# A change to a kernel

A Trainium2 kernel in raw Bass. Each change is traced through the code before it is run; then its result is given, and at the end why.

## The inputs

From the reference program:

~~~python
kernel_name = 'mk_adaln_d1_jaxref_r4_f7cf9a'
~~~

The reference program's inputs, by name, type and shape:

~~~text
L0_attn_x: float32 [4, 1024, 512]
L0_attn_ln1_g: float32 [512]
L0_attn_ln1_b: float32 [512]
L0_attn_ln2_g: float32 [512]
L0_attn_ln2_b: float32 [512]
L0_attn_tm_w: float32 [512]
L0_attn_tm_u: float32 [512]
L0_attn_tm_mu_r: float32 [512]
L0_attn_tm_mu_k: float32 [512]
L0_attn_tm_mu_v: float32 [512]
L0_attn_tm_Wr: float32 [512, 512]
L0_attn_tm_Wk: float32 [512, 512]
L0_attn_tm_Wv: float32 [512, 512]
L0_attn_tm_Wout: float32 [512, 512]
L0_attn_cm_mu_r: float32 [512]
L0_attn_cm_mu_k: float32 [512]
L0_attn_cm_Wr: float32 [512, 512]
L0_attn_cm_Wk: float32 [512, 512]
L0_attn_cm_Wv: float32 [512, 512]
L0_ffn_Wr: float32 [8, 512]
L0_ffn_Wg: float32 [8, 352, 512]
L0_ffn_Wu: float32 [8, 352, 512]
L0_ffn_Wd: float32 [8, 512, 352]
L0_ffn_Wsg: float32 [704, 512]
L0_ffn_Wsu: float32 [704, 512]
L0_ffn_Wsd: float32 [512, 704]
L0_c: float32 [4, 512]
L0_wmod: float32 [512, 3072]
~~~

## The kernel

This version passes the check below. Parts that the changes do not touch are left out, as marked.

~~~python
import math
from contextlib import ExitStack
import concourse.bass as bass
from concourse import mybir
ALU = mybir.AluOpType
ACT = mybir.ActivationFunctionType
AX = mybir.AxisListType
F32 = mybir.dt.float32
F32R = mybir.dt.float32r
I32 = mybir.dt.int32
P = 128
D = 512
C = D // P
B, T = 4, 1024
N = B * T
NT = N // P
TPB = T // P
EPS = 1e-5
E = 8
# ... lines 20 to 27 left out
NJ = NPAIR + NSINGLE
FU = 15
SPLIT = 19
# ... lines 31 to 36 left out
XS_ROWS = E * REGION + SPARE
GROUPS = [(0, 8), (8, 8), (16, 8), (24, 4), (28, 4)]
GT = max(size for _, size in GROUPS)
# ... lines 40 to 46 left out
        self.sem = sem
        self.at = {name: i + 1 for i, name in enumerate(names)}
    def done(self, n, name):
        return self.sem, n * len(self.at) + self.at[name]
# ... lines 51 to 53 left out
    def done(self, n, name):
        return self.sem_of[name], n + 1
class Tile:
    def __init__(self, pair, offset, count, first=0):
        self.pair, self.offset, self.count, self.first = pair, offset, count, first
# ... lines 59 to 75 left out
assert sum(is_single(j) for j in range(NJ)) == NSINGLE and not is_single(NJ - 1)
EARLY0 = 2 * FU
ROUTED0 = 2 * SPLIT
# ... lines 79 to 168 left out
    done = -lead
# ... lines 170 to 173 left out
        done = max(done, CHANNEL_UP_TO[n])
# ... lines 175 to 212 left out
def build(nc, io, out):
# ... lines 214 to 217 left out
    mod_d = scratch("mod_rows", [B, 6 * D])
# ... lines 219 to 223 left out
    xs_d = scratch("expert_in_rows", [XS_ROWS, D])
    ys_d = scratch("expert_out_rows", [NU * P, D])
    ctx = ExitStack()
    with ctx:
        def sem(name):
            return ctx.enter_context(nc.semaphore(name))
        def pair_of_sems(name):
            return [sem(f"{name}{p}") for p in range(2)]
        def steps(name, *names):
            return Steps(sem(name), *names)
        def flat(ap):
            return ap.rearrange("p a b -> p (a b)")
# ... lines 236 to 243 left out
        row_of_tile = tables.put("row_of_tile", [P, NJ], I32)
# ... lines 245 to 257 left out
        single_from = after_vecs.put("single_from", [P, 1, E])
# ... lines 259 to 277 left out
        first = w1_shelf
# ... lines 279 to 312 left out
        second = Shelf(nc, w1_at)
# ... lines 314 to 332 left out
        second.at = max(second.at, w1_at + 8 * 4 * C * D + 4 * (2 * D + D + 8 * D))
# ... lines 334 to 354 left out
        assert second.at <= route_at
        routing = Shelf(nc, route_at)
        slots = routing.put("slots", [P, 2, NT], I32)
        w1 = routing.put("w1", [P, NT, 1])
        w2 = routing.put("w2", [P, NT, 1])
        route = {name: routing.put("route_" + name, [P, GT, E]) for name in ("iota", "ex", "sc", "oh1", "oh2")}
        slot_f = Shelf(nc, routing.at - 2 * 4 * GT * E).put("slot_f", [P, 2 * NT, 1])
        out_slots = Shelf(nc, routing.at - 4 * GT * E).put("out_slots", [P, 2, NT], I32)
        assert GT * E == 2 * NT
# ... lines 364 to 367 left out
        region = routing.put("region", [P, 1, E])
# ... lines 369 to 371 left out
        assert routing.at <= kept_at
# ... lines 373 to 377 left out
        assert made.at <= sc_at + 4 * 2 * D
# ... lines 379 to 386 left out
        mod3 = third.put("mod3", [P, B, D])
        y_rows = third.put("y_rows", [P, 2, D])
        assert third.at <= w1_at
# ... lines 390 to 392 left out
        assert fourth.at <= route_at
        temp = Shelf(nc, w2_at + 4 * RAW)
        count = {name: temp.put("count_" + name, [P, 1, E]) for name in ("total", "padded", "even", "paired", "single", "pair_end", "single_end")}
# ... lines 396 to 404 left out
        row_f = temp.put("row_f", [P, NJ, 1])
        assert temp.at <= w2_at + 4 * (2 * RAW - D)
# ... lines 407 to 419 left out
        mod_t_in = pair_of_sems("mod_t_in")
        gb_in = sem("gb_in")
        x_in = pair_of_sems("x_in")
        h_out = pair_of_sems("h_out")
        hin_in = pair_of_sems("hin_in")
        x2_out = pair_of_sems("x2_out")
        x2_in = pair_of_sems("x2_in")
        x2r_in = pair_of_sems("x2r_in")
        xr_in = pair_of_sems("xr_in")
        xres_out = pair_of_sems("xres_out")
        h3_out = pair_of_sems("h3_out")
# ... lines 431 to 433 left out
        rs_in = sem("rs_in")
        rs_out = sem("rs_out")
        fb_in = pair_of_sems("fb_in")
        zero_out = sem("zero_out")
        raw_gu_in = pair_of_sems("raw_gu_in")
        raw_dn_in = pair_of_sems("raw_dn_in")
        mod3_in = sem("mod3_in")
        sx_in = pair_of_sems("sx_in")
        sr_in = pair_of_sems("sr_in")
        sc_in = pair_of_sems("sc_in")
        sc_out = pair_of_sems("sc_out")
        sc_last_in = pair_of_sems("sc_last_in")
        sc_last_out = sem("sc_last_out")
        pad_out = sem("pad_out")
        tail_out = sem("tail_out")
        ex_in = pair_of_sems("ex_in")
        ys_out = pair_of_sems("ys_out")
        y1_in = pair_of_sems("y1_in")
        y2_in = pair_of_sems("y2_in")
        final_out = pair_of_sems("final_out")
# ... lines 454 to 490 left out
        tk_pe = steps("tk_pe", "turned", "cv")
# ... lines 492 to 508 left out
        pads_zero = sem("pads_zero")
        dn_pad = sem("dn_pad")
        raw_pad = sem("raw_pad")
        hid_pad = sem("hid_pad")
        route_vec = sem("route_vec")
        route_exp = sem("route_exp")
        route_pe = sem("route_pe")
        route_done = sem("route_done")
# ... lines 517 to 534 left out
        def shared_halves(part, i):
            if part == "gu":
                return flat(gu_in[i][:]), flat(gu_hi[i][:]), flat(gu_lo[i][:])
            return flat(dn_in[i][:]), flat(dn_hi[i][:]), flat(dn_lo[i][:])
# ... lines 539 to 568 left out
        def mod_t_ready(t):
            batch = t.n // TPB
# ... lines 571 to 573 left out
                eng.wait_ge(h_out[p], 16 * (NT // 2))
        MOD_AT = [1, 2, 7, 8, 9, 14]
        MOD_DONE = MOD_AT[-1]
# ... lines 577 to 582 stand in the diff
        def load_raw_gu(sp, i, gu_rows):
            sp.dma_start(raw[i][:, 0:C * GU], gu_rows).then_inc(raw_gu_in[i], 16)
        def load_raw_dn(sp, i, dn_rows):
# ... lines 586 to 590 left out
        def wait_a2(eng):
            eng.wait_ge(*lg_vec.done(NT - 1, "copied"))
            for p in range(2):
                eng.wait_ge(xres_out[p], 16 * (NT // 2))
                eng.wait_ge(h3_out[p], 16 * (NT // 2))
# ... lines 596 to 601 left out
        def _(sp):
# ... lines 603 to 612 left out
            def store_mod(m):
                sp.wait_ge(mod_vec, MOD_AT[m])
                sp.dma_start(mod_d[:, m * D:(m + 1) * D], mod_rows[m]).then_inc(mod_out, 16)
# ... lines 616 to 628 left out
            for b in range(B):
                sp.dma_start(flat(mod1[:, b]), mod_d[b, 0:2 * D].partition_broadcast(P)).then_inc(mod1_in, 16)
# ... lines 631 to 636 left out
            sp.dma_start(u_bc[:], io["u"].partition_broadcast(P)).then_inc(u_in, 16)
# ... lines 638 to 643 left out
            def load_x(t):
                if t.pair is None and t.n < 3:
                    return
                row = sp.snap(t.n * P) if t.pair is not None else t.n * P
                if t.back(2).real():
                    sp.wait_ge(*lnh_vec.done(t.back(2).n, "scaled"))
                sp.dma_start(x_t[:, t.p, :], x_d[bass.ds(row, P), :]).then_inc(x_in[t.p], 16)
            def store_h(t):
                row = sp.snap(t.n * P) if t.pair is not None else t.n * P
                sp.wait_ge(*lnh_vec.done(t.n, "h"))
                sp.dma_start(h_d[bass.ds(row, P), :], h_t[:, t.p, :]).then_inc(h_out[t.p], 16)
            def spare_rows(t):
                if t.only(1):
                    for first in range(E * REGION, XS_ROWS, P):
                        sp.dma_start(xs_d[first:first + P, :], zero_rows[:]).then_inc(zero_out, 16)
            sp.wait_ge(zeroed, 1)
            def load_hin(t):
                row = sp.snap(t.n * P) if t.pair is not None else t.n * P
# ... lines 662 to 664 left out
                sp.dma_start(hin_t[:, t.p, :], h_d[bass.ds(row, P), :]).then_inc(hin_in[t.p], 16)
            def store_x2(t):
                row = sp.snap(t.n * P) if t.pair is not None else t.n * P
                sp.wait_ge(*x2_vec.done(t.n, "x2"))
                sp.dma_start(x2_d[bass.ds(row, P), :], hin_t[:, t.p, :]).then_inc(x2_out[t.p], 16)
            def load_x2(t):
                row = sp.snap(t.n * P) if t.pair is not None else t.n * P
# ... lines 672 to 674 left out
                sp.dma_start(x2_t[:, t.p, :], x2_d[bass.ds(row, P), :]).then_inc(x2_in[t.p], 16)
# ... lines 676 to 680 left out
            def load_shared_gu(i):
                sp.dma_start(flat(gu_in[i][:]), io["sh_gu"][i]).then_inc(sw_in[i], 16)
# ... lines 683 to 695 left out
            def load_gb(batch):
                sp.dma_start(gb_t[:], mod_d[batch, 5 * D:6 * D].partition_broadcast(P)).then_inc(gb_in, 16)
            def load_shared(t):
# ... lines 699 to 703 left out
                if t.pair is None and t.n == 2 * TPB + LAG + 1:
                    sp.wait_ge(*base_vec.done(TPB - 1, "gated"))
                    load_gb(1)
            def later_x2(t):
                if t.pair is not None or t.n >= 2:
                    load_x2(t)
            def load_mod(t):
                if t.n % TPB:
                    return
                batch = t.n // TPB
                if batch >= 2:
                    sp.wait_ge(*ln3_vec.done((batch - 1) * TPB - 1, "h3"))
                sp.dma_start(mod_t[:, batch % 2].rearrange("p a d -> p (a d)"),
                             mod_d[batch, 2 * D:5 * D].partition_broadcast(P)).then_inc(mod_t_in[batch % 2], 16)
# ... lines 718 to 744 left out
            def store_rs(v):
                if not 0 < v.n < 2 * FU or v.p:
# ... lines 747 to 751 left out
            def load_scattered(n):
                if n == 0:
                    sp.wait_ge(route_ones, 2)
                    sp.wait_ge(route_const, 4)
                if n >= 2:
                    sp.wait_ge(sc_out[n % 2], 32 * (n // 2))
                sp.wait_ge(h3_out[n % 2], 16 * (n // 2) + 16)
                sp.dma_start(sc_rows[:, n % 2, :], h3_d[n * P:(n + 1) * P, :]).then_inc(sc_in[n % 2], 16)
            def load_next_scattered(t):
                for n in scattered_at(t.n + 1):
                    load_scattered(n)
# ... lines 763 to 770 left out
            def time_step_and_gate_up(t):
                time_step(t)
                shared_gate_up(t)
# ... lines 774 to 787 stand in the diff
                    sp.wait_ge(sr_in[order % 2], 16 * (order // 2))
                sp.dma_start(base[:, n, :], xres_d[n * P:(n + 1) * P, :]).then_inc(sr_in[order % 2], 16)
            expert_of = {}
            def load_gu(j):
# ... lines 792 to 798 left out
                load_raw_gu(sp, j % 2, io["ex_gu"][bass.ds(expert_of[j], 1)].rearrange("a p c -> (a p) c"))
            def load_dn(j):
                if j >= 2:
                    sp.wait_ge(*rw_lo_vec.done(j - 2, "dn_lo"))
                if j >= NJ:
                    load_raw_dn(sp, j % 2, io["sh_dn"][j - NJ])
# ... lines 805 to 827 stand in the diff
                j, half = UNIT[ROUTED0 + k].load, UNIT[ROUTED0 + k].half
                column = table_column(j)
                first = sp.value_load(row_of_tile[0:1, column:column + 1], min_val=0,
                                      max_val=XS_ROWS - (P if is_single(j) else R))
                if k >= 2:
                    sp.wait_ge(*x_pe.done(k - 2, "turned"))
                sp.dma_start(ex_x[:, k % 2, :], xs_d[bass.ds(first + half * P, P), :]).then_inc(ex_in[k % 2], 16)
            sp.wait_ge(h3T_out, 16 * NT)
            sp.wait_ge(pad_out, 16 * E)
            for p in range(2):
                sp.wait_ge(sc_out[p], 32 * 13)
            sp.wait_ge(sc_last_out, 32 * (NT - 26))
            for k in range(3):
                load_rows(k)
            sp.wait_ge(rs_out, 16 * FU)
            def load_base(n):
# ... lines 844 to 846 left out
            def routed_step(unit):
                if unit.k + 3 < NU:
                    load_rows(unit.k + 3)
                if unit.begins and unit.load < FU:
                    load_base(unit.load)
                elif unit.begins and SPLIT <= unit.load < NT:
                    load_residual(unit.load)
                for j, part in LO_BEFORE[unit.u] + LO_AFTER[unit.u]:
                    if j + 2 < NJ + 2:
# ... lines 856 to 861 stand in the diff
                sp.wait_ge(*cb_vec.done(q, "out"))
                sp.dma_start(out_d[2 * q * P:2 * (q + 1) * P, :].rearrange("(a p) d -> p a d", p=P),
                             cb_out[:, q % 2]).then_inc(final_out[q % 2], 16)
# ... lines 865 to 871 left out
        def _(pool):
            pool.memset(ident[:], 0.0).then_inc(const_pool, 1)
            pool.iota(keep_i[:].rearrange("p (t c) -> p t c", c=C), [[0, NT // TPB], [1, TPB], [0, C]], base=0,
# ... lines 875 to 926 left out
            def scatter(n):
                pool.wait_ge(route_vec, (group_of(n) + 1) * ROUTE_OPS)
                pool.wait_ge(sc_in[n % 2], 16 * (n // 2) + 16)
                for k in range(2):
                    pool.indirect_dma_start(xs_d, bass.IndirectOffsetOnAxis(ap=slots[:, k, n:n + 1], axis=0),
# ... lines 932 to 935 left out
            def route_consts(t):
# ... lines 937 to 944 left out
                pool.tensor_copy(region[:, 0, :], region_i[:]).then_inc(route_const, 1)
# ... lines 946 to 972 left out
            pool.memset(y_rows[:, 0, :], 0.0).then_inc(pads_zero, 1)
# ... lines 974 to 979 left out
            def scatter_last(n):
                pool.wait_ge(route_vec, (group_of(n) + 1) * ROUTE_OPS)
# ... lines 982 to 992 left out
            for pair in range(NT // 2):
                for k, (rows, arrived) in enumerate(((cb_y1, y1_in), (cb_y2, y2_in))):
                    if pair >= 2:
                        pool.wait_ge(*(cb_vec.done(pair - 2, "both") if k else cb_act.done(pair - 2, "first")))
                    for a in range(2):
                        n = 2 * pair + a
                        pool.indirect_dma_start(rows[:, pair % 2, a, :], None, ys_d,
                                                bass.IndirectOffsetOnAxis(ap=out_slots[:, k, n:n + 1], axis=0)
                                                ).then_inc(arrived[pair % 2], 16)
        @block.scalar
        def _(act):
            act.wait_ge(c_in, 16)
            act.activation(cT[:], cT[:], ACT.Silu).then_inc(silu_c, 1)
            for i, w in enumerate(ORDER):
# ... lines 1007 to 1009 left out
                act.activation(flat(hi[w][:]), staged[i], ACT.Copy).then_inc(wsplit_hi, 1)
# ... lines 1011 to 1034 left out
            def rwhi(t):
# ... lines 1036 to 1038 left out
                act.activation(flat(rw_hi[:]), PS_TR[:], ACT.Copy).then_inc(rw_act.sem, 1)
# ... lines 1040 to 1060 left out
            def k2_of(t):
                if t.back(1).real():
                    act.wait_ge(*tk_pe.done(t.back(1).n, "turned"))
# ... lines 1064 to 1067 left out
            def k2hi(t):
                if t.back(1).real():
                    act.wait_ge(*tk_pe.done(t.back(1).n, "cv"))
                act.wait_ge(*tk_pe.done(t.n, "turned"))
                act.activation(flat(k2_hi[:]), PS_TK[:], ACT.Copy).then_inc(tk_act.sem, 1)
            def h3hi(t):
# ... lines 1074 to 1077 left out
                act.activation(flat(h3_hl[:, 0]), PS_T23[:], ACT.Copy).then_inc(t3_act.sem, 1)
# ... lines 1079 to 1093 left out
            def hidhi(u, follows=True):
# ... lines 1095 to 1097 left out
                act.activation(flat(hid_hi[:]), PS_H[:, 0:FK * P], ACT.Copy).then_inc(u_act.sem, 1)
# ... lines 1099 to 1110 left out
            def first_turned(t):
                if t.pair is None and t.n == LAG - 1:
# ... lines 1113 to 1117 left out
            def silu_of(v):
# ... lines 1119 to 1124 left out
                if v.n == 2 * FU - 1:
                    load_turned(FU + 1)
                else:
                    fused_turned(v.half + 1)
                if v.n == 2 * FU - 3:
                    act.wait_ge(*xh2_vec.done(NT - 1, "xhat"))
                    load_turned(FU)
# ... lines 1132 to 1136 left out
            def route_exp_of(g):
                if g is not None:
                    ex = route["ex"][:, 0:GROUPS[g][1], :]
                    act.wait_ge(route_vec, g * ROUTE_OPS + ROUTE_LESS_MAX)
                    act.activation(ex, ex, ACT.Exp).then_inc(route_exp, 1)
# ... lines 1142 to 1161 left out
            def routed_x_hi(k):
                if k >= 2:
                    act.wait_ge(*u_pe.done(ROUTED0 + k - 2, "up"))
                else:
                    act.wait_ge(*u_pe.done(max(u for u in UNIT if UNIT[u].early and UNIT[u].x_slot == k), "up"))
                act.wait_ge(*x_pe.done(k, "turned"))
                act.activation(flat(ex_x_hi[k % 2]), PS_X[:], ACT.Copy).then_inc(x_act.sem, 1)
            def expert_hi(j, part):
                if part == "gu":
                    act.wait_ge(*u_pe.done(LAST_OF[j - 2], "up"))
                    act.wait_ge(raw_gu_in[j % 2], 16 * (j // 2) + 16)
                    act.activation(flat(gu_hi[j % 2][:]), raw[j % 2][:, 0:C * GU], ACT.Copy).then_inc(rw_hi_act.sem, 1)
                else:
                    act.wait_ge(*u_pe.done(LAST_OF[j - 2], "down"))
                    act.wait_ge(raw_dn_in[j % 2], 32 * (j // 2) + 32)
                    act.activation(flat(dn_hi[j % 2][:]), raw[j % 2][:, C * GU:RAW], ACT.Copy).then_inc(rw_hi_act.sem, 1)
            def store_y(k):
                j, half = UNIT[ROUTED0 + k].load, UNIT[ROUTED0 + k].half
                column = table_column(j)
                first = NPAIR * R + (column - NPAIR) * P if is_single(j) else column * R + half * P
                act.wait_ge(*y_row_vec.done(k, "y"))
                act.dma_start(ys_d[first:first + P, :], y_rows[:, k % 2, :]).then_inc(ys_out[k % 2], 16)
# ... lines 1184 to 1196 stand in the diff
                unit = UNIT[u]
                for piece in HI_FIRST[u]:
                    expert_hi(*piece)
                if unit.k + 1 < NU:
                    routed_x_hi(unit.k + 1)
# ... lines 1202 to 1205 left out
                if unit.k >= NU - 2:
                    act.wait_ge(*u_pe.done(u, "up"))
                    load_turned(SPLIT + unit.k - (NU - 2))
                if unit.k >= 2:
                    store_y(unit.k - 2)
            def first_product(q):
# ... lines 1212 to 1214 left out
                elif q >= 2:
# ... lines 1216 to 1240 left out
        def _(dve):
            def split_lo(i):
                w = ORDER[i]
                dve.wait_ge(wsplit_hi, i + 1)
                dve.tensor_tensor(flat(lo[w][:]), staged[i], flat(hi[w][:]).bitcast(F32),
                                  ALU.subtract).then_inc(wsplit_lo, 1)
            def mod_row(m):
                dve.wait_ge(mod_mm, m + 1)
                step = MOD_AT[m - 1] if m else 0
                if m in (GA, GB):
                    dve.wait_ge(mod_vec, step)
                    dve.tensor_scalar(gate_sign, psum[m][0:B, :], 0.0, 2.0, ALU.is_ge, ALU.mult).then_inc(mod_vec, 1)
                    dve.tensor_scalar(gate_neg, psum[m][0:B, :], -1.0, 0.25, ALU.mult, ALU.max).then_inc(mod_vec, 1)
                    dve.wait_ge(mod_vec, step + 2)
                    dve.tensor_scalar(gate_sign, gate_sign, -1.0, None, ALU.add).then_inc(mod_vec, 1)
                    dve.tensor_tensor(gate_neg, psum[m][0:B, :], gate_neg, ALU.max).then_inc(mod_vec, 1)
                    dve.wait_ge(mod_vec, step + 4)
                    dve.tensor_tensor(mod_rows[m], gate_sign, gate_neg, ALU.mult).then_inc(mod_vec, 1)
                else:
                    dve.tensor_scalar(mod_rows[m], psum[m][0:B, :], 1.0 if m in (CA, CB) else 0.0, None,
# ... lines 1261 to 1274 left out
            dve.wait_ge(mod1_in, 16 * B)
            def split_staged(t):
                if t.pair is None and t.n == 0:
# ... lines 1278 to 1280 left out
            def split_last(t):
                if t.pair is None and t.n == 0:
# ... lines 1283 to 1295 left out
            def scaled(t):
                batch = t.n // TPB
                dve.wait_ge(*lnx_vec.done(t.n, "moments"))
                dve.scalar_tensor_tensor(xh[:], x_t[:, t.p, :], mv1[:, t.p, 0:1],
                                         mod1[:, bass.ds(batch, 1), 1, :].rearrange("p a d -> p (a d)"), ALU.subtract,
                                         ALU.mult).then_inc(lnh_vec.sem, 1)
            def h_of(t):
                batch = t.n // TPB
                if t.back(2).real():
                    dve.wait_ge(h_out[t.p], 16 * t.half)
                elif t.n == 0:
# ... lines 1307 to 1309 left out
                dve.scalar_tensor_tensor(h_t[:, t.p, :], xh[:], rstd1[:, t.p, :],
                                         mod1[:, bass.ds(batch, 1), 0, :].rearrange("p a d -> p (a d)"), ALU.mult,
# ... lines 1312 to 1324 left out
            def first_col(t):
                if t.back(1).real():
                    dve.wait_ge(*h1T_act.done(t.back(1).n, "h1T"))
                dve.tensor_tensor(h1T[:, t.p, :, 0:1], h1T[:, 1 - t.p, :, P:P + 1],
                                  keep[:, bass.ds(t.n * C, C)].unsqueeze(2), ALU.mult).then_inc(mix_vec.sem, 1)
# ... lines 1330 to 1379 left out
            def first_col_2(t):
                if t.back(1).real():
                    dve.wait_ge(*h2T_act.done(t.back(1).n, "h2T"))
                dve.tensor_tensor(h2T[:, t.p, :, 0:1], h2T[:, 1 - t.p, :, P:P + 1],
                                  keep[:, bass.ds(t.n * C, C)].unsqueeze(2), ALU.mult).then_inc(mix2_vec.sem, 1)
# ... lines 1385 to 1403 left out
            def y_of(t):
                dve.wait_ge(*tk_pe.done(t.n, "cv"))
# ... lines 1406 to 1411 left out
            def gated(t):
                dve.wait_ge(*mod_t_ready(t))
                dve.wait_ge(*res_vec.done(t.n, "x3"))
                dve.tensor_tensor(sr2[:, t.p, :], sr2[:, t.p, :], mod_t[:, t.n // TPB % 2, 0, :], ALU.mult).then_inc(res_vec.sem, 1)
# ... lines 1416 to 1480 left out
            def base_fused(tile, last_unit, follows):
                dve.wait_ge(*u_pe.done(last_unit, "down"))
                dve.wait_ge(gb_in, 16 * (tile // TPB) + 16)
# ... lines 1484 to 1492 left out
            taken = [0]
            def link(instruction):
                taken[0] += 1
                instruction.then_inc(route_vec, 1)
                dve.wait_ge(route_vec, taken[0])
            def less_max(g):
                n0, size = GROUPS[g]
                mx, ex = row["mx"][:, 0:size, :], route["ex"][:, 0:size, :]
                dve.wait_ge(*lg_vec.done(n0 + size - 1, "copied"))
                link(dve.tensor_reduce(mx[:, :, 0], logits[:, n0:n0 + size, :], AX.X, ALU.max))
                link(dve.tensor_tensor(ex, logits[:, n0:n0 + size, :], mx.to_broadcast([P, size, E]), ALU.subtract))
                assert taken[0] == g * ROUTE_OPS + ROUTE_LESS_MAX
            def best(size, w, one_hot):
                scores, tmp, iota = route["sc"][:, 0:size, :], route["ex"][:, 0:size, :], route["iota"][:, 0:size, :]
# ... lines 1507 to 1512 left out
            def softmax_and_first(g):
                n0, size = GROUPS[g]
                ex, total, rec = route["ex"][:, 0:size, :], row["sum"][:, 0:size, :], row["rec"][:, 0:size, :]
                dve.wait_ge(route_exp, g + 1)
                link(dve.tensor_reduce(total[:, :, 0], ex, AX.X, ALU.add))
                link(dve.reciprocal(rec, total))
                link(dve.tensor_tensor(route["sc"][:, 0:size, :], ex, rec.to_broadcast([P, size, E]), ALU.mult))
                dve.wait_ge(route_const, 4)
                best(size, w1[:, n0:n0 + size, :], route["oh1"][:, 0:size, :])
            def second(g):
                n0, size = GROUPS[g]
                scores, oh1, oh2 = (flat(route[name][:, 0:size, :]) for name in ("sc", "oh1", "oh2"))
                link(dve.scalar_tensor_tensor(scores, oh1, -2.0, scores, ALU.mult, ALU.add))
                best(size, w2[:, n0:n0 + size, :], route["oh2"][:, 0:size, :])
                link(dve.tensor_tensor(flat(hot[:, GT - size:GT, :]), oh1, oh2, ALU.add))
                assert taken[0] == g * ROUTE_OPS + ROUTE_HOT
            def row_slots(g):
                n0, size = GROUPS[g]
                pos, tmp, sums = route["sc"][:, 0:size, :], route["ex"][:, 0:size, :], row["s1"][:, 0:size, :]
# ... lines 1532 to 1534 left out
                assert taken[0] == g * ROUTE_OPS + ROUTE_RANK
                for k, name in enumerate(("oh1", "oh2")):
                    link(dve.tensor_tensor(tmp, route[name][:, 0:size, :], pos, ALU.mult))
                    link(dve.tensor_reduce(sums[:, :, 0], tmp, AX.X, ALU.add))
                    link(dve.tensor_copy(slots[:, k, n0:n0 + size], sums[:, :, 0]))
                assert taken[0] == (g + 1) * ROUTE_OPS
# ... lines 1541 to 1561 left out
            steady = [(logits_out, 3), (routing(3, row_slots), None), (routing(0, less_max), None),
                      (x3, 1), (gated, 1), (xres, 1), (mixes_2, -1), (fused_hidlo, LAG), (mix_lo_2, -1), (first_col_2, -2),
                      (stats_3, 1), (moments_3, 1), (xhat_2, -2), (fused_hid, LAG), (k2lo, 0), (h3lo, 2),
                      (routing(1, softmax_and_first), None), (routing(2, second), None),
# ... lines 1566 to 1581 left out
            for i in range(2):
                dve.memset(raw[i][F % P:P, RAW - D:RAW], 0.0).then_inc(raw_pad, 1)
# ... lines 1584 to 1586 left out
            def expert_tables():
                total, padded, even, paired = (count[name] for name in ("total", "padded", "even", "paired"))
                pair_end = count["pair_end"]
                iota = route["iota"][:, 0:1, :]
                link(dve.tensor_tensor(upto[:], iota.to_broadcast([P, E, E]),
# ... lines 1592 to 1597 stand in the diff
                link(dve.tensor_scalar(even_i[:], count_i[:], -R, None, ALU.bitwise_and))
                link(dve.tensor_copy(even[:, 0, :], even_i[:]))
                running(even, pair_end)
                link(dve.tensor_scalar(pair_end[:], pair_end[:], float(NPAIR * R), None, ALU.min))
# ... lines 1602 to 1608 stand in the diff
                running(single, single_end)
                link(dve.tensor_scalar(step_single[:], padded[:], -1.0, float(REGION), ALU.mult, ALU.add))
                link(dve.tensor_tensor(step_single[:, :, 0:E - 1], step_single[:, :, 0:E - 1], paired[:, :, 1:E], ALU.add))
                link(dve.tensor_scalar(step_single[:, :, E - 1:E], step_single[:, :, E - 1:E], float(SPARE_PAIRS * R), None,
                                       ALU.add))
                dve.wait_ge(table_const, 1)
                for ends, steps_of, p0, p1 in ((pair_end, step_pair, 0, NPAIR), (single_end, step_single, NPAIR, NJ)):
                    here = [P, p1 - p0, E]
# ... lines 1617 to 1622 stand in the diff
                link(dve.tensor_reduce(row_f[:, :, 0], steps_below[:], AX.X, ALU.add))
# ... lines 1624 to 1629 stand in the diff
                link(dve.tensor_tensor(single_from[:], region[:], paired[:], ALU.add))
                link(dve.tensor_scalar(begin_single[:], begin_single[:], float(NPAIR * R), None, ALU.add))
                link(dve.tensor_tensor(begin_single[:], begin_single[:], pair_end[:], ALU.subtract))
                link(dve.tensor_tensor(begin_pair[:, :, 1:E], single_end[:, :, 0:E - 1], padded[:, :, 0:E - 1], ALU.subtract))
# ... lines 1634 to 1654 stand in the diff
            def hid_of(u):
                dve.wait_ge(*u_pe.done(u - 2, "turned"))
# ... lines 1657 to 1662 stand in the diff
                dve.tensor_tensor(gated_t[:], PS_Y[:], mod3[:, n // TPB, :], ALU.mult).then_inc(base_vec.sem, 1)
                order = n - FU
                dve.wait_ge(sr_in[order % 2], 16 * (order // 2) + 16)
                if n >= 2 * COMBINED_FIRST:
# ... lines 1667 to 1669 left out
            def x_lo(k):
                dve.wait_ge(*x_act.done(k, "hi"))
                dve.tensor_tensor(flat(ex_x_lo[k % 2]), PS_X[:], flat(ex_x_hi[k % 2]).bitcast(F32),
                                  ALU.subtract).then_inc(x_vec.sem, 1)
            def expert_lo(j, part):
# ... lines 1675 to 1677 left out
                dve.tensor_tensor(flat(w_lo[j % 2][:]), raw[j % 2][:, cols], flat(w_hi[j % 2][:]).bitcast(F32),
                                  ALU.subtract).then_inc(rw_lo_vec.sem, 1)
            def y_of_unit(k):
                if k >= 2:
                    dve.wait_ge(ys_out[k % 2], 16 * (k // 2))
                dve.wait_ge(*u_pe.done(ROUTED0 + k, "down"))
                dve.tensor_copy(y_rows[:, k % 2, :], PS_Y[:]).then_inc(y_row_vec.sem, 1)
# ... lines 1685 to 1701 stand in the diff
                if unit.k + 1 < NU:
                    x_lo(unit.k + 1)
                hidlo_rows(u - 1)
# ... lines 1705 to 1711 left out
                else:
                    base_of(SPLIT - 1)
            def weighted(q):
# ... lines 1715 to 1722 left out
                batch = q // (TPB // 2)
                dve.tensor_tensor(cb_out[:, p], cb_out[:, p], mod3[:, batch:batch + 1, :].to_broadcast([P, 2, D]),
                                  ALU.mult).then_inc(cb_vec.sem, 1)
            def combined(q):
# ... lines 1727 to 1729 left out
                if q >= COMBINED_FIRST:
                    for n in range(2 * q, 2 * q + 2):
                        order = n - FU
# ... lines 1733 to 1737 left out
            for u in range(LATE0, UNITS):
                unit = UNIT[u]
                pairs = [q for q in range(NT // 2) if combined_at(q) == (unit.n, unit.half)]
                if unit.n == SPLIT + 1 and not unit.half:
                    for k in range(2):
                        dve.wait_ge(fb_in[k], 16 * len(range(k, FU, 2)))
# ... lines 1744 to 1764 left out
        def _(pe):
            pe.wait_ge(silu_c, 1)
            for m in range(6):
                if m % 2 == 0:
                    pe.wait_ge(wmod_in[m // 2], 16 * C)
                for c in range(C):
                    last = pe.matmul(psum[m][0:B, :], cT[:, c, :], wmod[:, c, m * D:(m + 1) * D], start=(c == 0),
# ... lines 1772 to 1783 left out
            def r(t):
                if t.back(1).real():
                    pe.wait_ge(*sr_act.done(t.back(1).n, "sr"))
                if t.pair is None and t.n == 0:
# ... lines 1788 to 1836 left out
            def tk(t):
# ... lines 1838 to 1840 left out
                turn(pe, PS_TK, k2_t).then_inc(tk_pe.sem, 1)
            def cv(t):
# ... lines 1843 to 1847 left out
                product(pe, cv_bank(t.n)[:], chunks_of(k2_hi), chunks_of(k2_lo), chunks_of(hi["v2"]),
                        chunks_of(lo["v2"])).then_inc(tk_pe.sem, 1)
# ... lines 1850 to 1881 left out
            def fused_up(v):
# ... lines 1883 to 1897 left out
                if g is not None:
                    pe.wait_ge(route_vec, g * ROUTE_OPS + ROUTE_RANK)
# ... lines 1900 to 1912 left out
            def rank(g):
                n0, size = GROUPS[g]
                first = GT - size
                pe.wait_ge(route_ones, 2)
                pe.wait_ge(route_vec, g * ROUTE_OPS + ROUTE_HOT)
# ... lines 1918 to 1938 left out
            ramp = [(later_r2, 0), (router, 3), (tk, 1), (later_k2, 0), (t2, -2), (cv, 1), (t3, 2)]
            middle = [(r2, 0), (router, 3), (tk, 1), (k2, 0), (cv, 1), (fused_up, LAG), (tk, 0), (t3, 2), (cv, 0), (router, 2), (t2, -2)]
            steady = [(r2, 0), (k2, 0), (fused_up, LAG), (tk, 0), (t3, 2), (fused_down, LAG), (cv, 0),
                      (rank_in_step, None), (router, 2), (t2, -2)]
            channel_step = by_phase(before, ramp, middle, steady)
            def time_step_with_first(t):
# ... lines 1945 to 1948 left out
                elif t.only(NT + 1):
# ... lines 1950 to 1955 left out
            def up(u):
# ... lines 1957 to 1961 left out
                elif not unit.half:
# ... lines 1963 to 1965 left out
                if u == EARLY0:
                    pe.wait_ge(*lg_vec.done(NT - 1, "copied"))
                    pe.wait_ge(*u_vec.done(2 * FU - 1, "hid"))
                elif u == EARLY0 + 1:
                    pe.wait_ge(*t3_vec.done(NT - 1, "h3_lo"))
                    pe.wait_ge(*y_vec.done(NT - 1, "y"))
                else:
                    pe.wait_ge(*u_vec.done(u - 2, "hid"))
                    if u == EARLY0 + 2:
                        pe.wait_ge(route_vec, (len(GROUPS) - 1) * ROUTE_OPS + ROUTE_RANK)
# ... lines 1976 to 1984 left out
            def down(u):
                unit = UNIT[u]
                if unit.routed:
                    if unit.k:
                        pe.wait_ge(*y_row_vec.done(unit.k - 1, "y"))
                    else:
                        pe.wait_ge(*base_vec.done(SPLIT - 1, "gated"))
                    if unit.begins:
                        pe.wait_ge(*rw_lo_vec.done(unit.load, "dn_lo"))
                elif not unit.half:
# ... lines 1995 to 2002 left out
            def turn_rows(k):
                if k:
                    pe.wait_ge(*x_vec.done(k - 1, "lo"))
                pe.wait_ge(ex_in[k % 2], 16 * (k // 2) + 16)
                turn(pe, PS_X, ex_x[:, k % 2, :]).then_inc(x_pe.sem, 1)
# ... lines 2008 to 2013 stand in the diff
                    fused_last_down(u - 1)
                    continue
                if u == EARLY0 + 1:
# ... lines 2017 to 2024 stand in the diff
    import numpy as np
    import concourse.bacc as bacc
# ... lines 2027 to 2048 left out
    out = nc.dram_tensor("out", (B, T, D), F32, kind="ExternalOutput").ap()
# ... lines 2050 to 2052 left out
~~~

## The check

Each version is built for the chip and then run in the instruction-level simulator with its race detector on. The run must end, and the outputs must be finite and agree with the reference within bounds. A version can fail by a data race, a semaphore race, a deadlock, NaN or inf, wrong values, a read of memory that it has not written, or a refusal by the build. The simulator fills memory that was never written with NaN and refuses most reads of bytes that still belong to an earlier tile.

## Change 1, to the kernel above

~~~diff
--- before.py
+++ after.py
@@ -577,6 +577,9 @@
         CONSTS = 5
         ROUTE_OPS = 25
         ROUTE_LESS_MAX, ROUTE_HOT, ROUTE_RANK = 2, 17, 19
+        EARLY_BATCHES = range(FU // TPB, (SPLIT - 1) // TPB + 1)
+        PAD_ROWS_AT = len(GROUPS) * ROUTE_OPS + 3
+        SHIFTS_AT = PAD_ROWS_AT + 35
         def bridge(dve, which, reached):
             dve.wait_ge(*reached)
             dve.tensor_copy(bridge_col[:, which:which + 1], eps[:])
@@ -774,14 +777,11 @@
             joined(lead, time_lag, time_step_and_gate_up, channel_step_and_rows)
             def load_last_scattered(n):
                 sp.dma_start(last_rows(n), h3_d[n * P:(n + 1) * P, :]).then_inc(sc_last_in[n // 30], 16)
-            wait_a2(sp)
-            for n in range(24, 26):
-                load_scattered(n)
-            for n in range(26, 30):
-                load_last_scattered(n)
-            sp.wait_ge(raw_pad, 2)
-            for b in range(B):
+            sp.wait_ge(*tk_pe.done(NT - 1, "cv"))
+            def load_mod3(b):
                 sp.dma_start(mod3[:, b, :], mod_d[b, 5 * D:6 * D].partition_broadcast(P)).then_inc(mod3_in, 16)
+            for b in EARLY_BATCHES:
+                load_mod3(b)
             def load_residual(n):
                 order = n - FU
                 if order >= 2:
@@ -805,23 +805,35 @@
                 else:
                     load_raw_dn(sp, j % 2, io["ex_dn"][bass.ds(expert_of[j], 1)].rearrange("a f d -> (a f) d"))
             def pad_rows(e):
+                if e >= 2:
+                    sp.wait_ge(pad_out, 16 * (e - 1))
                 first = sp.value_load(pad_row[0:1, e:e + 1], min_val=e * REGION, max_val=e * REGION + N)
                 sp.dma_start(xs_d[bass.ds(first, P), :], y_rows[:, 0, :]).then_inc(pad_out, 16)
+            wait_a2(sp)
+            for n in range(24, 26):
+                load_scattered(n)
+            for n in range(26, 30):
+                load_last_scattered(n)
             for n in range(FU, FU + 2):
                 load_residual(n)
             sp.wait_ge(*base_vec.done(FU - 1, "base"))
             sp.dma_start(xres_d[(FU - 1) * P:FU * P, :], rs_t[:]).then_inc(rs_out, 16)
-            for n in range(FU + 2, SPLIT):
-                load_residual(n)
+            sp.wait_ge(pads_zero, 1)
+            sp.wait_ge(route_vec, PAD_ROWS_AT)
+            for e in range(E // 2):
+                pad_rows(e)
             for n in range(30, NT):
                 sp.wait_ge(sc_out[n % 2], 32 * 13)
                 load_last_scattered(n)
+            for e in range(E // 2, E):
+                pad_rows(e)
+            sp.wait_ge(raw_pad, 2)
             sp.wait_ge(route_done, 1)
             load_gu(0)
             load_dn(0)
-            sp.wait_ge(pads_zero, 1)
-            for e in range(E):
-                pad_rows(e)
+            for n in range(FU + 2, SPLIT):
+                load_residual(n)
+            sp.wait_ge(route_vec, SHIFTS_AT)
             load_gu(1)
             load_dn(1)
             def load_rows(k):
@@ -856,6 +868,9 @@
                         (load_gu if part == "gu" else load_dn)(j + 2)
             load_gu(2)
             load_dn(2)
+            for b in range(B):
+                if b not in EARLY_BATCHES:
+                    load_mod3(b)
             for u in range(ROUTED0, LATE0):
                 routed_step(UNIT[u])
             for q in range(COMBINED_FIRST):
@@ -1184,13 +1199,14 @@
             for u in range(EARLY0, ROUTED0):
                 unit = UNIT[u]
                 hidhi(u - 1)
+                if u == ROUTED0 - 1:
+                    routed_x_hi(0)
                 for piece in HI_FIRST[u]:
                     expert_hi(*piece)
                 silu(u, unit.slot)
                 if unit.half and unit.n + 2 < SPLIT:
                     act.wait_ge(*u_pe.done(u, "up"))
                     load_turned(unit.n + 2)
-            routed_x_hi(0)
             act.wait_ge(h3T_out, 16 * NT)
             expert_hi(0, "dn")
             for u in range(ROUTED0, LATE0):
@@ -1592,6 +1608,7 @@
                                        route["iota"][:, 0, :].unsqueeze(2).to_broadcast([P, E, E]), ALU.is_le))
                 link(dve.tensor_tensor(total[:], carry[:], region[:], ALU.subtract))
                 link(dve.tensor_copy(pad_row[:], carry[:, 0, :]))
+                assert taken[0] == PAD_ROWS_AT
                 link(dve.tensor_scalar(count_i[:], total[:, 0, :], float(P - 1), None, ALU.add))
                 link(dve.tensor_scalar(count_i[:], count_i[:], -P, None, ALU.bitwise_and))
                 link(dve.tensor_copy(padded[:, 0, :], count_i[:]))
@@ -1602,7 +1619,7 @@
                 link(dve.tensor_copy(paired[:], pair_end[:]))
                 link(dve.tensor_tensor(paired[:, :, 1:E], pair_end[:, :, 1:E], pair_end[:, :, 0:E - 1], ALU.subtract))
                 link(dve.tensor_scalar(step_pair[:], paired[:], -1.0, float(REGION), ALU.mult, ALU.add))
-            def tile_tables():
+            def tile_ends():
                 padded, paired, single = (count[name] for name in ("padded", "paired", "single"))
                 pair_end, single_end = count["pair_end"], count["single_end"]
                 link(dve.tensor_tensor(single[:], padded[:], paired[:], ALU.subtract))
@@ -1617,6 +1634,8 @@
                     link(dve.tensor_tensor(below[:, p0:p1, :], ends[:].to_broadcast(here), first_row[:, p0:p1, :], ALU.is_le))
                     link(dve.tensor_tensor(steps_below[:, p0:p1, :], below[:, p0:p1, :], steps_of[:].to_broadcast(here),
                                            ALU.mult))
+            def tile_tables():
+                paired = count["paired"]
                 link(dve.tensor_reduce(eid_f[:, :, 0], below[:], AX.X, ALU.add))
                 link(dve.tensor_scalar(eid_f[:], eid_f[:], float(E - 1), None, ALU.min))
                 link(dve.tensor_copy(eid[:], eid_f[:, :, 0]))
@@ -1624,6 +1643,10 @@
                 link(dve.tensor_tensor(row_f[:, :, 0], row_f[:, :, 0], first_row[:, :, 0], ALU.add))
                 link(dve.tensor_tensor(row_f[:, NPAIR:NJ, :], row_f[:, NPAIR:NJ, :],
                                        paired[:, :, 0:1].to_broadcast([P, NSINGLE, 1]), ALU.add))
+                dve.tensor_copy(row_of_tile[:], row_f[:, :, 0]).then_inc(route_done, 1)
+            def slot_shifts():
+                padded, paired, single = (count[name] for name in ("padded", "paired", "single"))
+                pair_end, single_end = count["pair_end"], count["single_end"]
                 begin_pair, begin_single = shift["pair"], shift["single"]
                 link(dve.tensor_tensor(begin_pair[:], pair_end[:], paired[:], ALU.subtract))
                 link(dve.tensor_tensor(begin_single[:], single_end[:], single[:], ALU.subtract))
@@ -1634,21 +1657,26 @@
                 link(dve.tensor_scalar(begin_pair[:, :, 1:E], begin_pair[:, :, 1:E], -1.0, -float(NPAIR * R + REGION),
                                        ALU.mult, ALU.add))
                 link(dve.tensor_tensor(begin_pair[:, :, 1:E], begin_pair[:, :, 1:E], pair_end[:, :, 0:E - 1], ALU.add))
-                dve.tensor_copy(row_of_tile[:], row_f[:, :, 0]).then_inc(route_done, 1)
-            def result_slots():
+                assert taken[0] == SHIFTS_AT, taken[0]
+            every = [P, 2 * NT, E]
+            def slots_past(which):
                 past = y_rows[:, 1, :].rearrange("p (n e) -> p n e", e=E)
-                every = [P, 2 * NT, E]
-                link(dve.tensor_copy(slot_f[:, :, 0], flat(slots[:])))
-                for froms, name, added in ((region, "pair", "sc"), (single_from, "single", "ex")):
+                if which == 0:
+                    link(dve.tensor_copy(slot_f[:, :, 0], flat(slots[:])))
+                for froms, name, added in (((region, "pair", "sc"), (single_from, "single", "ex"))[which],):
                     link(dve.tensor_tensor(past, slot_f[:].to_broadcast(every), froms[:].to_broadcast(every), ALU.is_ge))
                     link(dve.tensor_tensor(past, past, shift[name][:].to_broadcast(every), ALU.mult))
                     link(dve.tensor_reduce(flat(route[added][:]), past, AX.X, ALU.add))
+            def first_slots():
+                slots_past(0)
+            def result_slots():
+                slots_past(1)
                 for added in ("sc", "ex"):
                     link(dve.tensor_tensor(slot_f[:, :, 0], slot_f[:, :, 0], flat(route[added][:]), ALU.add))
                 dve.tensor_copy(flat(out_slots[:]), slot_f[:, :, 0]).then_inc(slots_done, 1)
             LAST = len(GROUPS) - 1
-            BEFORE_HID = {0: (softmax_and_first, second), 2: (expert_tables,), 3: (result_slots,)}
-            AFTER_HID = {1: (row_slots,), 2: (tile_tables,)}
+            BEFORE_HID = {0: (softmax_and_first, second), 2: (expert_tables,), 3: (tile_tables,), 4: (first_slots,)}
+            BEHIND_HID = {1: (row_slots,), 2: (tile_ends,), 3: (slot_shifts,), 4: (result_slots,)}
             def pieces(table, u):
                 for piece in table.get(u - EARLY0, ()):
                     piece(*([LAST] if piece in (softmax_and_first, second, row_slots) else []))
@@ -1657,6 +1685,8 @@
                 hid_rows(u, UNIT[u].slot, UNIT[u].slot)
             def base_of(n):
                 if n == FU:
+                    dve.wait_ge(mod3_in, 16 * len(EARLY_BATCHES))
+                elif n == SPLIT:
                     dve.wait_ge(mod3_in, 16 * B)
                 dve.wait_ge(*u_pe.done(2 * n + 1 + (0 if n < SPLIT else NU), "down"))
                 dve.wait_ge(*base_vec.done(n - 1, "base"))
@@ -1685,17 +1715,18 @@
             for u in range(EARLY0, ROUTED0):
                 unit = UNIT[u]
                 hidlo_rows(u - 1)
+                if u == ROUTED0 - 1:
+                    x_lo(0)
                 pieces(BEFORE_HID, u)
                 for piece in LO_BEFORE[u]:
                     expert_lo(*piece)
                 hid_of(u)
+                pieces(BEHIND_HID, u)
                 if not unit.half:
                     if unit.n == FU:
                         base_fused(FU - 1, 2 * FU - 1, True)
                     else:
                         base_of(unit.n - 1)
-                pieces(AFTER_HID, u)
-            x_lo(0)
             expert_lo(0, "dn")
             for u in range(ROUTED0, LATE0):
                 unit = UNIT[u]
@@ -2008,6 +2039,8 @@
             for u in range(EARLY0, UNITS):
                 if ROUTED0 <= u < LATE0 - 1:
                     turn_rows(u + 1 - ROUTED0)
+                elif u == ROUTED0 - 1:
+                    turn_rows(0)
                 turn_hid(u - 1)
                 up(u)
                 if u == EARLY0:
@@ -2017,8 +2050,6 @@
                     pe.wait_ge(*u_vec.done(EARLY0, "hid"))
                     rank(len(GROUPS) - 1)
                 down(u - 1)
-                if u == ROUTED0 - 1:
-                    turn_rows(0)
             turn_hid(UNITS - 1)
             down(UNITS - 1)
 def kernel(**inputs):
~~~

### Trace

1. Hunks, in order.
 - Constants: `EARLY_BATCHES = range(15 // 8, 18 // 8 + 1)` = {1, 2}; `PAD_ROWS_AT` = 5·25+3 = 128; `SHIFTS_AT` = 163.
 - SP: `wait_a2` and the 24..29 loads move down. A wait on `tk_pe` cv is added, and `mod3` batches 1 and 2 are loaded first.
 - SP: `pad_rows` gains a wait on `pad_out`. Pads 0..3 go before the loads of 30 and 31, pads 4..7 after them. `raw_pad`, `route_done`, `load_gu(0)`, residuals 17 and 18, and a `SHIFTS_AT` wait follow.
 - SP: `mod3` batches 0 and 3 load after `load_dn(2)`.
 - ACT: `routed_x_hi(0)` moves into u = 37.
 - DVE: table code is split into `tile_ends`, `tile_tables`, `slot_shifts`, `first_slots` and `result_slots`. `base_of` has two `mod3_in` waits, `BEHIND_HID` pieces run before `base_of`, and `x_lo(0)` moves into u = 37.
 - PE: `turn_rows(0)` moves ahead of `turn_hid(36)`.

2. Do the counts asserted at build time hold? `row_slots(4)` ends at 125. `expert_tables` then links `upto`, `total` and `pad_row`: 128, as asserted. After that come `count_i` twice, `padded`, `even_i`, `even`, `running` (R links), the min, two `paired` and `step_pair`: 9+R. `tile_ends` has 1+R+3+4 = 8+R, `tile_tables` has 6, `slot_shifts` has 8. The sum is 31+2R, so 35 needs R = 2. The body of `running` is left out; two links (multiply by `upto`, reduce) fit. The assertion states the author's measured number.

3. Are the temporaries alive long enough? `temp` sits inside `raw[1]`, at `w2_at + 4 * RAW`. `load_gu(1)` is now behind `sp.wait_ge(route_vec, SHIFTS_AT)`, after the last `count` reader in `slot_shifts`, and behind `route_done`, which covers the `row_f` reader. `slot_shifts` runs at u = 33, after `tile_ends` at u = 32 wrote `single` and `single_end`. `shift` was already read after `load_gu(1)` could start, so it lies elsewhere. `slot_f` is written by `slots_past(0)`, and `slots_past(1)` reads it in the same u = 34 with `hid_of` between; `link` waits after each write. `single_from` is written at u = 33. These close.

4. `load_gu(0)` keeps `raw_pad` 2 and `route_done` in front, and `eid` is written by a link before the copy that increments `route_done`. That closes too.

5. `mod3_in`: the first two DMAs give 32, and DVE waits `16 * len(EARLY_BATCHES)` = 32 at `base_of(15)`. Could batches 0 and 3 feed that wait? They follow `load_dn(2)`, which waits `rw_lo_vec.done(0, "dn_lo")`. DVE issues `expert_lo(0, "dn")` after the whole early loop, so after the 32 wait. Every increment issued by then is needed. Tiles 15..18 lie in batches 1 and 2; `base_of(19)` waits 64. The place of the first `weighted` against `base_of(19)` is in left-out lines.

6. What did `mod3`'s bytes hold at the earlier load? `tk_pe.done(31, "cv")` is the 64th increment, behind all channel-mix matmuls. The start of `third` is left out, so no finding rests on it.

7. Deadlock. SP waits `base` of tile 14 (DVE u = 30), then `pads_zero`, then `route_vec` 128 (DVE u = 32 before hid). Residuals 15 and 16 are loaded before that, so `base_of(15)` at u = 32 and `base_of(16)` at u = 34 have data. `route_done` comes at u = 33 and 163 behind hid at u = 33. Nothing on DVE up to there needs the later SP work: `base_of(17)` is at u = 36, and residual 17 waits only `sr_in[0]` ≥ 16. `sc_out` 32·13 needs scatters 24 and 25, whose loads precede.
 PE at u = 37 does `turn_rows(0)`, waiting `ex_in[0]`, which needs pads, scatters and `rs_out`, none of them waiting on u = 37. ACT at u = 37 does `hidhi(36)`, then `routed_x_hi(0)`, waiting at most up(37). PE reaches up(37) after `turn_rows(0)` and `turn_hid(36)`; its wait is hid 35. DVE `x_lo(0)` waits ACT only. There is no cycle.

8. Pads and data. `pad_row` is the final `carry`, written before 128. Pads write rows past each expert's last scattered row, so they meet no row of scatters 24..31; the old order also left pads unordered with the last scatters. `y_rows[:, 0]` is next written by `y_of_unit(0)`, behind `sp.wait_ge(pad_out, 16 * E)` through `load_rows`. `past` uses slot 1. These close.

9. Now the added wait:
 `if e >= 2: sp.wait_ge(pad_out, 16 * (e - 1))`, followed by `sp.dma_start(...).then_inc(pad_out, 16)`.
 By hand: e = 0 issues, with no wait. e = 1 issues, with no wait. e = 2 waits for 16 while DMAs 0 and 1 are both in flight on the one semaphore `pad_out`. Which increment meets 16?
 Both DMAs start on the SP queue, but the Trainium skill's page on DMA says completion is not FIFO per issuing engine, and that a wait with two DMAs in flight on one semaphore can be filled by the later one's engine completions; it asks for one semaphore per in-flight slot. So 16 can be met by DMA 0, by DMA 1, or by parts of both. e = 3 waits 32 with up to three increments issued; e = 7 waits 96 with seven issued, again one more than the threshold. Nothing else orders DMA 0 against DMA 1: `value_load` reads `pad_row` and waits for no DMA.
 Is there a line that separates them? Between e = 3 and e = 4 stand the `sc_out` waits and the loads of 30 and 31, which do not wait on `pad_out`.
 Is the ambiguity harmless to data? Each pad reads unchanged zeros and writes its own rows, and the total 128 is awaited later, so values do not suffer. The ambiguous wait is still a semaphore race as the check names it. The printed code otherwise splits such streams by `pair_of_sems`, or waits for the full total, as in `mod1_in` 16·B; `sc_last_in[n // 30]` is split as well.

10. Do other new waits share this form? `sr_in[order % 2]` has one DMA in flight per parity: residual 17 waits 16 on parity 0 after one DMA, 18 likewise on parity 1. `mod3_in` closed in step 5. `route_vec` increments come one at a time, each awaited by `link`. Only `pad_out` remains.

11. Weighing: orders, lifetimes and counts close as far as printed. The `pad_out` wait at e = 2 is met on every schedule with two unordered increments issued, so it is expected to be reported as a semaphore race, before any output is compared. The doubt left is whether the checker treats DMAs of one queue as completing in order; if it does, the version would likely pass.

Verdict before the run: it fails with a semaphore race (chance of passing: 33 in 100).

### Result

The version failed with a semaphore race.

~~~text
SemaphoreRace: SP (I-1089) waits for semaphore $159 pad_out >= 16, which can be met by SP (I-1072) (incremented it to 16) and also by SP (I-1086) (incremented it to 32): on hardware the wait may pass after either.
~~~

## Trying a fix

Step 9 found this fault: SP's wait for `pad_out` at 16 is the one at `e = 2`, and I-1072 and I-1086 are likely pads 0 and 1. A repair must count every increment already issued, so `pad_rows(e)` waits for `16 * e` from `e = 1` on.

~~~diff
--- before.py
+++ after.py
@@ -806,6 +806,6 @@
                     load_raw_dn(sp, j % 2, io["ex_dn"][bass.ds(expert_of[j], 1)].rearrange("a f d -> (a f) d"))
             def pad_rows(e):
-                if e >= 2:
-                    sp.wait_ge(pad_out, 16 * (e - 1))
+                if e:
+                    sp.wait_ge(pad_out, 16 * e)
                 first = sp.value_load(pad_row[0:1, e:e + 1], min_val=e * REGION, max_val=e * REGION + N)
                 sp.dma_start(xs_d[bass.ds(first, P), :], y_rows[:, 0, :]).then_inc(pad_out, 16)
~~~

Each wait now needs all `e` earlier pads, and pad `e` is issued after it, so no uncounted increment can meet it. The last wait for `16 * E` likewise counts all eight. The pads wait on nothing later, so no deadlock is added. Left open is a fault hidden behind this one: the early `mod3` load into bytes of `third`, or the first `weighted` against the batches 0 and 3, both resting on left-out lines. Chance of passing: 79 in 100.

The patched version passed the check.

The pass confirms that counting every issued pad closes the race. The `mod3` load and `weighted`, named as left open, raised nothing in the simulator; the patched version was not run on a chip. The patch cures the ambiguous wait but adds more order than needed: pads 0 and 1 could be in flight together, and now each pad waits for the one before it. So the sentence in the try that a repair must count every increment already issued is too strict. Removing the wait, as in the passing kernel, or giving the pads one semaphore per parity with one pad in flight on each, would also remove the ambiguity. No other printed place needs mending.

## Why change 1 failed

A wait for less than the total issued on one semaphore names no particular DMA, unless the increments it leaves out are ordered after the wait or after the counted ones. The message reports one case of this rule, and the Trainium skill's DMA page gives the ground: DMAs from one issuing engine need not complete in order.

On a chip the ambiguous wait could pass early, but by the printed code it guards no data: each pad copies the same zeros to its own rows, and readers stood behind `sp.wait_ge(pad_out, 16 * E)`, the full 128. So only the checker objects; a chip is not run. In the passing kernel the pads had no wait between them, only that total.

The trace in hindsight. The forecast before the run was right, and step 9 decided it. Recounted, its 16, 32, 96 and 128 hold, as do step 2's 31+2R and step 5's 32 and 64. One detail of step 7 is false: `ex_in[0]` does not need `rs_out`, since `sp.wait_ge(rs_out, 16 * FU)` stands after the first three `load_rows` calls; its finding of no cycle does not depend on it. Step 3's places for `temp` and `shift`, and step 7's `x_slot` wait on ACT, rest on left-out lines. The assertions on `PAD_ROWS_AT` and `SHIFTS_AT` held, since the program was built, and with step 2's count this gives R = 2. The patched version differs from the failing one only in the wait inside `pad_rows`. Its pass supports, in the simulator, step 7's finding of no deadlock, steps 3 and 8, and step 5's single `mod3_in` with its two waits.

To carry over. When a wait is added between DMAs that share one semaphore, check that every increment it does not count is ordered after the wait or after the increments that it counts. Otherwise a DMA that it does not count can help to meet it, even one from the same queue. Where the engine that waits also issues all the DMAs on the semaphore, a threshold equal to everything issued so far is one way to be safe, since the later increments are then issued behind the wait.
